# A change to a kernel

A Trainium2 kernel in Tile. Each change is traced through the code before it is run; then its result is given, and at the end why.

## The inputs

From the reference program:

~~~python
kernel_name = 'mk_conv_attn_hybrid_d4_conv_nchw96_3f3673'
~~~

The reference program's inputs, by name, type and shape:

~~~text
x: float32 [4, 96, 64, 64]
L0_conv_Win: float32 [192, 96]
L0_conv_conv_w: float32 [192, 1, 3, 3]
L0_conv_conv_b: float32 [192]
L0_conv_sel_w: float32 [4, 38, 192]
L0_conv_dt_w: float32 [4, 192, 6]
L0_conv_dt_b: float32 [4, 192]
L0_conv_A_logs: float32 [768, 16]
L0_conv_Ds: float32 [768]
L0_conv_ln_g: float32 [192]
L0_conv_ln_b: float32 [192]
L0_conv_Wout: float32 [96, 192]
L1_conv_w1: float32 [576, 96]
L1_conv_g1: float32 [576]
L1_conv_b1: float32 [576]
L1_conv_m1: float32 [576]
L1_conv_v1: float32 [576]
L1_conv_wd: float32 [576, 1, 3, 3]
L1_conv_gd: float32 [576]
L1_conv_bd: float32 [576]
L1_conv_md: float32 [576]
L1_conv_vd: float32 [576]
L1_conv_w2: float32 [96, 576]
L1_conv_g2: float32 [96]
L1_conv_b2: float32 [96]
L1_conv_m2: float32 [96]
L1_conv_v2: float32 [96]
L2_attn_w1: float32 [192, 96]
L2_attn_bn1_gamma: float32 [192]
L2_attn_bn1_beta: float32 [192]
L2_attn_bn1_mean: float32 [192]
L2_attn_bn1_var: float32 [192]
L2_attn_r: float32 [192, 192]
L2_attn_i: float32 [192, 192]
L2_attn_rb: float32 [192]
L2_attn_ib: float32 [192]
L2_attn_w2: float32 [96, 192]
L2_attn_bn2_gamma: float32 [96]
L2_attn_bn2_beta: float32 [96]
L2_attn_bn2_mean: float32 [96]
L2_attn_bn2_var: float32 [96]
L2_ffn_W1: float32 [384, 96]
L2_ffn_b1: float32 [384]
L2_ffn_W2: float32 [96, 384]
L2_ffn_b2: float32 [96]
L3_attn_Wqkv: float32 [96, 288]
L3_attn_bqkv: float32 [288]
L3_attn_Wff: float32 [96, 96]
L3_attn_bff: float32 [96]
L3_ffn_W1: float32 [384, 96]
L3_ffn_b1: float32 [384]
L3_ffn_W2: float32 [96, 384]
L3_ffn_b2: float32 [96]
~~~

## The kernel

This version passes the check below.

~~~python
from contextlib import ExitStack
import numpy as np
import concourse.bass as bass
import concourse.tile as tile
from concourse import mybir
from concourse._compat import with_exitstack
F32 = mybir.dt.float32
F16 = mybir.dt.float16
F8 = mybir.dt.float8e5
AF = mybir.ActivationFunctionType
ALU = mybir.AluOpType
AX = mybir.AxisListType
PSUM = bass.MemoryType.PSUM
B, C, H, W = 4, 96, 64, 64
L = H * W
K, NS, R, DI = 4, 16, 6, 192
NE = R + 2 * NS
HID, NT1 = 576, 5
FF = 4 * C
CH = 512
NCH = L // CH
RPC = CH // W
NTOK = L // 128
NI, NJ = DI // 32, NS // 4
POOL_C = (1, 3, 6, 8, 10, 13, 15, 18, 20, 22)
ROWB = 256
FRONT_WORK, TAIL_WORK, HEAD_WORK = 320.0, 1100.0, 230.0
ROWS1 = [128, 128, 128, 128, 64]
COLS = [
    ("convb_a", 1), ("convb_b", 1), ("ds_a", 4), ("ds_b", 4), ("one", 1),
    ("lng_a", 1), ("lng_b", 1), ("lnb_a", 1), ("lnb_b", 1), ("alog", 96),
    ("gd", 5), ("bd", 5), ("md", 5), ("vd", 5),
    ("wd", 45), ("g2", 1), ("b2", 1), ("m2", 1), ("v2", 1),
    ("bn2_g", 1), ("bn2_b", 1), ("bn2_m", 1), ("bn2_v", 1),
    ("f2_b1", 3), ("f2_b2", 1), ("f3_b1", 3), ("f3_b2", 1), ("bff", 1),
]
ROWS = [
    ("convw", 9 * DI), ("g1", HID), ("b1", HID), ("m1", HID), ("v1", HID), ("g2", C), ("v2", C),
    ("bn1_g", DI), ("bn1_b", DI), ("bn1_m", DI), ("bn1_v", DI), ("bn2_g", C), ("bn2_v", C),
    ("rd", DI), ("id", DI),
]
CST = [
    ("ident", 128), ("cen_a", ROWB), ("cen_b", ROWB), ("stack", 32), ("grp", C), ("mean_a", C), ("mean_b", C),
    ("cen", 128), ("mean", 128), ("r1", 128), ("r2", 128), ("mask", C),
]
def _offsets(fields):
    at, out = 0, {}
    for name, n in fields:
        out[name] = slice(at, at + n)
        at += n
    return out, at
COL, NCOL = _offsets(COLS)
ROW, NROW = _offsets(ROWS)
CS, NCS = _offsets(CST)
@with_exitstack
def hybrid_kernel(ctx: ExitStack, tc: tile.TileContext, a: dict):
    nc = tc.nc
    mm = nc.tensor.matmul
    act = nc.scalar.activation
    load = nc.sync.dma_start
    store = nc.sync.dma_start
    pool = lambda name, bufs=1, **kw: ctx.enter_context(tc.tile_pool(name=name, bufs=bufs, **kw))
    small = pool("small")
    psum = pool("psum", space=PSUM)
    dram1 = pool("dram1", space=bass.MemoryType.DRAM)
    dram2 = pool("dram2", bufs=2, space=bass.MemoryType.DRAM)
    BANKS = {"mm": 3, "da": 2, "h": 2, "y": 1}
    alone = []
    def bank(tag="mm"):
        if alone and tag == "mm":
            alone.append(alone.pop(0))
            tag = alone[-1]
        return psum.tile([128, CH], F32, name=f"ps_{tag}", tag=tag, bufs=BANKS[tag])
    tc.keep_in_program_order(nc.scalar.preload_act_table_set("natural_log_exp_and_others"))
    eps = small.tile([128, 1], F32, name="eps")
    nc.gpsimd.memset(eps, 1e-5)
    cols = small.tile([128, NCOL], F32, name="cols")
    load(cols, a["cols"])
    cst = small.tile([128, NCS], F32, name="cst")
    load(cst, a["cst"])
    def const(name, rows=slice(0, 128)):
        return cst[rows, CS[name]]
    def col(name, i=0, rows=slice(0, 128)):
        at = COL[name].start + i
        return cols[rows, at : at + 1]
    def load_row(pool, name, parts, out=None):
        t = pool.tile([parts, ROW[name].stop - ROW[name].start], F32, name=f"row_{name}") if out is None else out
        load(t, a["rows"][:, ROW[name]].partition_broadcast(parts))
        return t
    def rsqrt(out, var):
        act(out, var, AF.Ln, bias=eps[: out.shape[0]])
        act(out, out, AF.Exp, scale=-0.5)
    def bn_fold(pool, g, b, m, v, name):
        s = pool.tile(list(g.shape), F32, name=f"{name}_s")
        t = pool.tile(list(g.shape), F32, name=f"{name}_t")
        rsqrt(s, v)
        nc.vector.tensor_mul(s, s, g)
        nc.vector.tensor_mul(t, m, s)
        nc.vector.tensor_sub(t, b, t)
        return s, t
    def weight(name, shape, key=None):
        t = small.tile(shape, F32, name=name)
        load(t, a[key or name])
        return t
    sel = weight("sel", [128, 2, 2, 128])
    dtw = weight("dtw", [128, K, DI])
    w1 = weight("w1", [128, HID], "w1_t")
    w2 = weight("w2", [128, NT1, C], "w2_t")
    wkv = weight("wkv", [128, 2 * C])
    wq = weight("wq", [C, C + 1], "wq_t")
    wff = weight("wff", [C, C])
    wa2 = weight("wa2", [128, 2, C], "wa2_t")
    taps = small.tile([128, 9, DI], F32, name="taps")
    aneg = small.tile([128, 96], F32, name="aneg")
    ds_a = small.tile([128, 1], F32, name="ds_a")
    ds_b = small.tile([64, 1], F32, name="ds_b")
    wout_bias = small.tile([C, 1], F32, name="wout_bias")
    wc_a = small.tile([128, C], F32, name="wc_a")
    wc_b = small.tile([128, C], F32, name="wc_b")
    wa1 = small.tile([128, DI], F32, name="wa1")
    rdid = small.tile([128, DI], F32, name="rdid")
    rib = small.tile([128, DI], F32, name="rib")
    m2 = small.tile([128, C], F32, name="m2")
    diags = dram1.tile([128, NT1, 9, 128], F32, name="diags")
    ffn = []
    with tc.tile_pool(name="prep", bufs=1) as pp:
        win = pp.tile([128, DI], F32, name="win")
        load(win, a["win_t"])
        load_row(pp, "convw", 128, taps.rearrange("p t d -> p (t d)"))
        nc.vector.tensor_mul(taps, taps, win.unsqueeze(1).to_broadcast([128, 9, DI]))
        act(aneg, cols[:, COL["alog"]], AF.Exp)
        nc.vector.tensor_scalar(aneg, aneg, -1.0, None, ALU.mult)
        nc.vector.reduce_sum(ds_a, cols[:, COL["ds_a"]], axis=AX.X)
        nc.vector.reduce_sum(ds_b, cols[:64, COL["ds_b"]], axis=AX.X)
        wo_a = pp.tile([128, C], F32, name="wo_a")
        wo_b = pp.tile([64, C], F32, name="wo_b")
        load(wo_a, a["wout_t"][0:128])
        load(wo_b, a["wout_t"][128:DI])
        p = bank()
        mm(p[:C, 0:1], lhsT=wo_a, rhs=col("lnb_a"), start=True, stop=False)
        mm(p[:C, 0:1], lhsT=wo_b, rhs=col("lnb_b", rows=slice(0, 64)), start=False, stop=True)
        nc.vector.tensor_copy(wout_bias, p[:C, 0:1])
        nc.vector.tensor_scalar(wo_a, wo_a, col("lng_a"), None, ALU.mult)
        nc.vector.tensor_scalar(wo_b, wo_b, col("lng_b", rows=slice(0, 64)), None, ALU.mult)
        for wc, lo in ((wc_a, 0), (wc_b, 128)):
            p = bank()
            mm(p[:, :C], lhsT=const("cen_a")[:, lo : lo + 128], rhs=wo_a, start=True, stop=False)
            mm(p[:, :C], lhsT=const("cen_b", slice(0, 64))[:, lo : lo + 128], rhs=wo_b, start=False, stop=True)
            nc.vector.tensor_copy(wc, p[:, :C])
        s, t = bn_fold(pp, *(load_row(pp, n, C + 1) for n in ("g1", "b1", "m1", "v1")), "bn_1")
        nc.vector.tensor_mul(w1[:C], w1[:C], s[:C])
        nc.vector.tensor_copy(w1[C : C + 1], t[C : C + 1])
        sd, td = bn_fold(small, *(cols[:, COL[n]] for n in ("gd", "bd", "md", "vd")), "bn_d")
        _, t2 = bn_fold(small, *(cols[:C, COL[n]] for n in ("g2", "b2", "m2", "v2")), "bn_2")
        g2r, v2r = load_row(pp, "g2", 128), load_row(pp, "v2", 128)
        rsqrt(v2r, v2r)
        nc.vector.tensor_mul(v2r, v2r, g2r)
        nc.vector.tensor_mul(w2, w2, v2r.unsqueeze(1).to_broadcast([128, NT1, C]))
        for t in range(NT1):
            dg = pp.tile([128, 9, 128], F32, name="dg", bufs=2)
            wd = cols[:, COL["wd"].start + 9 * t : COL["wd"].start + 9 * t + 9]
            nc.vector.tensor_mul(
                dg, const("ident").unsqueeze(1).to_broadcast([128, 9, 128]),
                wd.unsqueeze(2).to_broadcast([128, 9, 128]),
            )
            store(diags[:, t], dg)
        load_row(small, "rd", 64, rdid[0:64])
        load_row(small, "id", 64, rdid[64:128])
        nc.gpsimd.memset(wa1, 0.0)
        w1t = pp.tile([C, DI], F32, name="w1t")
        load(w1t, a["wa1_t"])
        s, t = bn_fold(pp, *(load_row(pp, n, C + 1) for n in ("bn1_g", "bn1_b", "bn1_m", "bn1_v")), "bna")
        nc.vector.tensor_mul(wa1[0:C], w1t, s[0:C])
        nc.vector.tensor_copy(wa1[C : C + 1], t[C : C + 1])
        g, v = load_row(pp, "bn2_g", 128), load_row(pp, "bn2_v", 128)
        rsqrt(v, v)
        nc.vector.tensor_mul(v, v, g)
        nc.vector.tensor_mul(wa2, wa2, v.unsqueeze(1).to_broadcast([128, 2, C]))
        _, ta2 = bn_fold(small, *(cols[:C, COL[n]] for n in ("bn2_g", "bn2_b", "bn2_m", "bn2_v")), "bnb")
        for at in (0, 1):
            load(rib[64 * at : 64 * at + 1], a["rib"][at : at + 1])
            nc.vector.tensor_scalar(rib[64 * at : 64 * at + 1], rib[64 * at : 64 * at + 1], 64.0, None, ALU.mult)
        for n in ("f2", "f3"):
            wq1 = small.tile([128, FF], F8, name=f"{n}_w1q")
            wq2 = small.tile([128, 3, C], F8, name=f"{n}_w2q")
            bq = small.tile([128, 4], F32, name=f"{n}_bq")
            w1f = pp.tile([128, FF], F32, name="w1f")
            w2f = pp.tile([128, 3, C], F32, name="w2f")
            b8 = pp.tile([128, 4], F8, name="b8")
            load(w1f, a[f"{n}_w1_t"])
            load(w2f, a[f"{n}_w2_t"])
            nc.vector.tensor_copy(wq1, w1f, saturate=False)
            nc.vector.tensor_copy(wq2, w2f, saturate=False)
            at = COL[f"{n}_b1"].start
            nc.vector.tensor_copy(b8, cols[:, at : at + 4], saturate=False)
            nc.vector.tensor_copy(bq, b8)
            ffn.append((wq1, wq2, bq))
        nc.gpsimd.memset(m2, 0.0)
    sp = pool("scan", bufs=2)
    bp = pool("beside", bufs=2)
    xp = small.tile([128, H + 2, W + 2], F32, name="xp")
    nc.gpsimd.memset(xp, 0.0)
    nc.gpsimd.memset(xp[C : C + 1], 1.0)
    xn = xp[:, 1 : H + 1, 1 : W + 1]
    def xn_rows(c, rows=128):
        return xn[:rows, c * RPC : (c + 1) * RPC, :]
    def big(name):
        return bp.tile([128, 6144], F32, name=name, tag="big", bufs=2)
    def tmp(name):
        return bp.tile([128, CH], F32, name=name, tag="tmp", bufs=8)
    def images(name, shape, zero=None):
        out = []
        for i in range(2):
            t = dram1.tile(shape, F32, name=f"{name}{i}")
            if zero is not None:
                zero(t)
            out.append(t)
        return out
    def zero_rows(t):
        store(t[C:], a["zeros"][: 128 - C])
    def zero_chunks(t):
        store(t[:, DI:, :].rearrange("c p l -> p c l"), a["zeros"].rearrange("p (c l) -> p c l", c=NCH))
    d_delta = [images(f"delta{k}_", [NCH, DI, CH]) for k in range(K)]
    d_du = [images(f"du{k}_", [NCH, DI, CH]) for k in range(K)]
    d_bc = [images(f"bc{k}_", [NCH, 2 * NS, CH]) for k in range(K)]
    d_y = [images(f"y{o}_", [NCH, ROWB, CH], zero_chunks) for o in range(2)]
    d_x1 = images("x1_", [128, H + 2, W + 2], lambda t: store(t, a["padded"]))
    d_x2 = images("x2_", [128, L], zero_rows)
    d_x3 = images("x3_", [128, L], zero_rows)
    d_x4 = images("x4_", [128, L], zero_rows)
    def chunk(c):
        return slice(c * CH, (c + 1) * CH)
    def split(t):
        return t.rearrange("p (a b) -> p a b", a=RPC)
    def view(t, o, c):
        if o == 0:
            return split(t[:, chunk(c)])
        return t.rearrange("p (h w) -> p w h", h=H)[:, c * RPC : (c + 1) * RPC, :]
    def group_norm(b):
        xt = big("x")[:C, :L]
        for c in range(NCH):
            load(xt[:, chunk(c)], a["x"][b][:, chunk(c)])
        st = bp.tile([C, NCH, nc.vector.BN_STATS_DIM], F32, name="gn_st", bufs=1)
        for c in range(NCH):
            nc.vector.bn_stats(st[:, c, :], xt[:, chunk(c)])
            yield 1.2
        mv = bp.tile([C, 2], F32, name="gn_mv", bufs=1)
        nc.vector.bn_aggr(mv, st.rearrange("p c s -> p (c s)"))
        grp = const("grp", slice(0, C))
        gm = bp.tile([C, 4], F32, name="gn_g", bufs=1)
        p = bank()
        mm(p[:C, 0:1], lhsT=grp, rhs=mv[:, 0:1], start=True, stop=True)
        nc.vector.tensor_copy(gm[:, 0:1], p[:C, 0:1])
        nc.vector.tensor_sub(gm[:, 1:2], mv[:, 0:1], gm[:, 0:1])
        nc.vector.scalar_tensor_tensor(gm[:, 1:2], gm[:, 1:2], gm[:, 1:2], mv[:, 1:2], ALU.mult, ALU.add)
        p = bank()
        mm(p[:C, 0:1], lhsT=grp, rhs=gm[:, 1:2], start=True, stop=True)
        rsqrt(gm[:, 2:3], p[:C, 0:1])
        nc.vector.scalar_tensor_tensor(gm[:, 3:4], gm[:, 0:1], -1.0, gm[:, 2:3], ALU.mult, ALU.mult)
        for c in range(NCH):
            act(xp[:C, 1 + c * RPC : 1 + (c + 1) * RPC, 1 : W + 1], split(xt[:, chunk(c)]),
                AF.Identity, scale=gm[:, 2:3], bias=gm[:, 3:4])
            yield 1.2
    def input_conv(u):
        ua, ub = big("ua")[:, :L], big("ub")[:, :L]
        u[:] = [ua, ub]
        for c in range(0, NCH, 2):
            pa, pb = (bank(), bank()), bank()
            for t in range(9):
                dy, dx = divmod(t, 3)
                rhs = [xp[:, e * RPC + dy : e * RPC + dy + RPC, dx : dx + W] for e in (c, c + 1)]
                for e in (0, 1):
                    mm(pa[e], lhsT=taps[:, t, 0:128], rhs=rhs[e], start=t == 0, stop=t == 8)
                for e in (0, 1):
                    mm(pb[64 * e : 64 * e + 64], lhsT=taps[:, t, 128:DI], rhs=rhs[e], start=t == 0, stop=t == 8)
                yield 3.6
            for e in (0, 1):
                cs = chunk(c + e)
                act(ua[:, cs], pa[e], AF.Identity, bias=col("convb_a"))
                for dup in (0, 64):
                    act(ub[dup : dup + 64, cs], pb[64 * e : 64 * e + 64], AF.Identity,
                        bias=col("convb_b", rows=slice(64 * e, 64 * e + 64)))
        with tc.high_priority():
            act(ua, ua, AF.Silu)
            last = act(ub, ub, AF.Silu)
            with tc.issue_after(last.ins):
                nc.scalar.preload_act_table_set("natural_log_exp_and_others")
    def scan_inputs(b, u, o, c):
        ua, ub = u
        i = b % 2
        p = bank()
        mm(p, lhsT=sel[:, o, 0, :], rhs=view(ua, o, c), start=True, stop=False)
        mm(p, lhsT=sel[:, o, 1, :], rhs=view(ub, o, c), start=False, stop=True)
        xd = tmp("xd")
        act(xd, p, AF.Identity, bias=col("one"))
        yield 2.4
        for e in (0, 1):
            store(d_bc[o + 2 * e][i][c], xd[64 * e : 64 * e + 2 * NS])
        for part in range(3):
            p = bank()
            if part < 2:
                mm(p, lhsT=dtw[:, o + 2 * part, 0:128], rhs=xd, start=True, stop=True)
                at = [(slice(0, 128), o + 2 * part, slice(0, 128))]
            else:
                for e in (0, 1):
                    mm(p[64 * e : 64 * e + 64], lhsT=dtw[:, o + 2 * e, 128:DI], rhs=xd, start=True, stop=True)
                at = [(slice(64 * e, 64 * e + 64), o + 2 * e, slice(128, DI)) for e in (0, 1)]
            z = tmp("z")
            act(z, p, AF.Abs)
            act(z, z, AF.Exp, scale=-1.0)
            act(z, z, AF.Ln, bias=1.0)
            yield 1.2
            nc.vector.scalar_tensor_tensor(p, p, 0.0, z, ALU.max, ALU.add)
            g = tmp("g")
            nc.vector.tensor_mul(split(g), split(p), view(ub if part == 2 else ua, o, c))
            nc.scalar.copy(z, p)
            yield 1.2
            for rows, k, ch in at:
                store(d_delta[k][i][c][ch], z[rows])
                store(d_du[k][i][c][ch], g[rows])
    def skip_term(b, u):
        for c in range(NCH):
            for t, lo, d in ((u[0], 0, ds_a), (u[1], 128, ds_b)):
                m = d.shape[0]
                s = tmp("skip")
                act(s[:m], t[:m, chunk(c)], AF.Copy, scale=d)
                store(d_y[0][b % 2][c][lo : lo + m], s[:m])
                yield 0.7
    PASSES = ((0, 1, 2, 3), (4, 5))
    def scan(b, beside, work):
        owed = 0.0
        im = b % 2
        steps = [(k, n, NCH - 1 - n if k >= 2 else n) for k in range(K) for n in range(NCH)]
        def load_states(s, j):
            k, _, c = s["step"]
            for name, at in (("B", 4 * j), ("C", NS + 4 * j)):
                t = sp.tile([128, CH], F32, name=f"rep_{name}", bufs=5)
                load(t, d_bc[k][im][c][at : at + 4].unsqueeze(0).to_broadcast([32, 4, CH]))
                s[name][j] = t
        def load_channels(s, i):
            k, _, c = s["step"]
            for name, of in (("d", d_delta), ("g", d_du)):
                t = sp.tile([128, CH], F32, name=f"rep_{name}", bufs=6)
                load(t, of[k][im][c][32 * i : 32 * i + 32].unsqueeze(1).to_broadcast([32, 4, CH]))
                s[name][i] = t
        def fresh(at):
            return {"step": steps[at], "B": {}, "C": {}, "d": {}, "g": {}}
        cur = fresh(0)
        for i in range(NI):
            load_channels(cur, i)
        for j in range(NJ):
            load_states(cur, j)
        before = None
        for at, (k, n, c) in enumerate(steps):
            nxt = fresh(at + 1) if at + 1 < len(steps) else None
            if nxt is not None:
                load_states(nxt, 0)
            order = slice(None, None, -1) if k >= 2 else slice(None)
            end = 0 if k >= 2 else CH - 1
            after = sp.tile([128, NI * NJ], F32, name="state") if n < NCH - 1 else None
            dest = d_y[k % 2][im][c]
            t = 0
            for chans in PASSES:
                rows = 32 * len(chans)
                yt = sp.tile([128, CH], F32, name="yt")
                here = dest[32 * chans[0] : 32 * chans[0] + rows]
                if k != 1:
                    load(yt[:rows], here)
                y = bank("y")
                for j in range(NJ):
                    hcs = []
                    for i in chans:
                        pool_c = t in POOL_C
                        av = (k * NI + i) * NJ + j
                        da = bank("da")
                        act(da, cur["d"][i], AF.Exp, scale=aneg[:, av : av + 1])
                        db = sp.tile([128, CH], F32, name="db", bufs=3)
                        nc.gpsimd.tensor_mul(db, cur["g"][i], cur["B"][j])
                        h = sp.tile([128, CH], F32, name="hs") if pool_c else bank("h")
                        nc.vector.tensor_tensor_scan(
                            h[:, order], da[:, order], db[:, order],
                            0.0 if n == 0 else before[:, t : t + 1], ALU.mult, ALU.add,
                        )
                        if after is not None:
                            nc.scalar.copy(after[:, t : t + 1], h[:, end : end + 1])
                        hc = sp.tile([128, CH], F32, name="hc", bufs=7)
                        (nc.gpsimd if pool_c else nc.vector).tensor_mul(hc, h, cur["C"][j])
                        hcs.append((i % 4, hc))
                        if nxt is not None and j == NJ - 1:
                            load_channels(nxt, i)
                        t += 1
                        owed += work / (len(steps) * NI * NJ)
                        while owed > 0.0:
                            owed -= next(beside, 1e9)
                    with ExitStack() as behind:
                        for q, hc in reversed(hcs):
                            m = mm(y[32 * q : 32 * q + 32], lhsT=const("stack"), rhs=hc,
                                   start=j == 0, stop=j == NJ - 1)
                            behind.enter_context(tc.issue_after(m.ins))
                    if nxt is not None and len(chans) == 2 and j < NJ - 1:
                        load_states(nxt, j + 1)
                if k == 1:
                    nc.scalar.copy(yt[:rows], y[:rows])
                else:
                    nc.vector.tensor_add(yt[:rows], yt[:rows], y[:rows])
                store(here, yt[:rows])
            before = after
            cur = nxt
    def scan_output(b):
        im = b % 2
        ya, yb = big("ya")[:, :L], big("yb")[:, :L]
        for t, lo in ((ya, 0), (yb, 128)):
            load(t.rearrange("p (c l) -> p c l", c=NCH), d_y[1][im][:, lo : lo + 128, :].rearrange("c p l -> p c l"))
        for c in range(NCH):
            y = []
            for t, lo in ((ya, 0), (yb, 128)):
                s = tmp("yrow")
                load(s, d_y[0][im][c][lo : lo + 128])
                p = bank()
                mm(split(p), lhsT=const("ident"),
                   rhs=t.rearrange("p (w h) -> p h w", h=H)[:, c * RPC : (c + 1) * RPC, :], start=True, stop=True)
                yield 1.2
                nc.vector.tensor_add(s, s, p)
                y.append(s)
            q = []
            for lo in (0, 128):
                p = bank()
                mm(p, lhsT=const("cen_a")[:, lo : lo + 128], rhs=y[0], start=True, stop=False)
                mm(p, lhsT=const("cen_b")[:, lo : lo + 128], rhs=y[1], start=False, stop=True)
                s = tmp("sq")
                act(s, p, AF.Square)
                q.append(s)
                yield 2.4
            v = bank()
            mm(v[:C], lhsT=const("mean_a"), rhs=q[0], start=True, stop=False)
            mm(v[:C], lhsT=const("mean_b"), rhs=q[1], start=False, stop=True)
            r = tmp("r")
            rsqrt(r[:C], v[:C])
            po = bank()
            mm(po[:C], lhsT=wc_a, rhs=y[0], start=True, stop=False)
            mm(po[:C], lhsT=wc_b, rhs=y[1], start=False, stop=True)
            yield 4.8
            nc.vector.tensor_mul(r[:C], r[:C], po[:C])
            x = tmp("xc")
            load(x[:C], a["x"][b][:, chunk(c)])
            nc.vector.scalar_tensor_tensor(x[:C], r[:C], wout_bias, x[:C], ALU.add, ALU.add)
            store(d_x1[im][:C, 1 + c * RPC : 1 + (c + 1) * RPC, 1 : W + 1], split(x[:C]))
    def conv_block(b):
        im = b % 2
        diag = big("diag")[:, : NT1 * 9 * 128].rearrange("p (t n m) -> p t n m", t=NT1, n=9)
        load(diag, diags)
        for c in range(NCH):
            xin = bp.tile([128, RPC + 2, W + 2], F32, name="xin")
            load(xin, d_x1[im][:, c * RPC : (c + 1) * RPC + 2, :])
            h1 = big("h1")[:, : NT1 * (RPC + 2) * (W + 2)].rearrange("p (t h w) -> p t h w", t=NT1, h=RPC + 2)
            h2 = []
            for t, rows in enumerate(ROWS1):
                for half in (slice(0, 5), slice(5, 10)):
                    p = bank()[:rows, : 5 * (W + 2)].rearrange("p (a b) -> p a b", a=5)
                    mm(p, lhsT=w1[:, t * 128 : t * 128 + rows], rhs=xin[:, half, :], start=True, stop=True)
                    act(h1[:rows, t, half, :], p, AF.Relu)
                    yield 0.8
                def tap(i):
                    dy, dx = divmod(i, 3)
                    return h1[:rows, t, dy : dy + RPC, dx : dx + W]
                if alone and t in (1, 3):
                    p = tmp("acc")
                    acc = split(p[:rows])
                    nc.vector.tensor_scalar(acc, tap(0), col("wd", 9 * t, slice(0, rows)), None, ALU.mult)
                    for i in range(1, 9):
                        nc.vector.scalar_tensor_tensor(
                            acc, tap(i), col("wd", 9 * t + i, slice(0, rows)), acc, ALU.mult, ALU.add
                        )
                else:
                    p = bank()
                    for i in range(9):
                        mm(p[:rows], lhsT=diag[:rows, t, i, :rows], rhs=tap(i), start=i == 0, stop=i == 8)
                        if i % 3 == 2:
                            yield 3.6
                h = tmp("h2")
                act(h[:rows], p[:rows], AF.Relu, bias=td[:rows, t : t + 1], scale=sd[:rows, t : t + 1])
                h2.append(h)
            po = bank()
            for t, rows in enumerate(ROWS1):
                mm(po[:C], lhsT=w2[:rows, t, :], rhs=h2[t][:rows], start=t == 0, stop=t == NT1 - 1)
            yield 6.0
            o = tmp("o")
            nc.vector.scalar_tensor_tensor(
                split(o[:C]), split(po[:C]), t2, xin[:C, 1 : RPC + 1, 1 : W + 1], ALU.add, ALU.add
            )
            store(d_x2[im][:C, chunk(c)], o[:C])
    def layer_norm(x, out, rows=128):
        p = bank()
        mm(p, lhsT=const("cen"), rhs=x, start=True, stop=True)
        r = tmp("r")
        act(r, p, AF.Square)
        yield 1.2
        v = bank()
        mm(v, lhsT=const("mean"), rhs=r, start=True, stop=True)
        rsqrt(r, v)
        yield 1.2
        if out.dtype == F8:
            nc.vector.tensor_tensor(out, r, p, ALU.mult, saturate=False)
        else:
            nc.vector.tensor_mul(out, split(r[:rows]), split(p[:rows]))
    def feed_forward(x, weights):
        wq1, wq2, bq = weights
        xq = bp.tile([128, CH], F8, name="xq")
        yield from layer_norm(x, xq)
        hq = bp.tile([128, 3, CH], F8, name="hq", bufs=1)
        for m in range(3):
            p = bank()
            mm(p, lhsT=wq1[:, m * 128 : (m + 1) * 128], rhs=xq, start=True, stop=True)
            acc = bp.tile([128, CH], F16, name="acc16")
            nc.scalar.copy(acc, p)
            yield 1.2
            nc.vector.tensor_scalar(acc, acc, bq[:, m : m + 1], 0.0, ALU.add, ALU.max)
            nc.scalar.activation(hq[:, m, :], acc, AF.Copy, saturate=False)
        p = bank()
        for m in range(3):
            mm(p[:C], lhsT=wq2[:, m, :], rhs=hq[:, m, :], start=m == 0, stop=m == 2)
        acc = bp.tile([128, CH], F16, name="acc16")
        nc.scalar.copy(acc[:C], p[:C])
        yield 1.2
        nc.vector.tensor_scalar(acc[:C], acc[:C], bq[:C, 3:4], None, ALU.add)
        nc.vector.tensor_add(x[:C], x[:C], acc[:C])
    def load_x(src, c):
        x = tmp("xc")
        load(x, src[:, chunk(c)])
        return x
    def spectral(b, then):
        im = b % 2
        for c in range(NCH):
            yield from layer_norm(load_x(d_x2[im], c), xn_rows(c, C), C)
        tok = xn.rearrange("p a b -> p b a")
        for hh in range(2):
            hs = slice(hh * C, (hh + 1) * C)
            d = big("d").rearrange("p (h n) -> p h n", h=C)
            for g in range(16):
                p = bank()
                for e in range(4):
                    for s in (0, 64):
                        mm(p[s : s + 64, e * C : (e + 1) * C], lhsT=tok[:, g * 4 + e, :], rhs=wa1[:, hs],
                           start=True, stop=True)
                yield 1.5
                nc.vector.scalar_tensor_tensor(
                    d[:, :, g * 4 : g * 4 + 4].rearrange("p h n -> p n h"),
                    p[:, : 4 * C].rearrange("p (n h) -> p n h", n=4), 0.0,
                    rdid[:, hs].unsqueeze(1).to_broadcast([128, 4, C]), ALU.max, ALU.mult,
                )
                if g == 0:
                    for at in (0, 64):
                        one = d[at : at + 1, :, 0]
                        nc.vector.tensor_add(one, one, rib[at : at + 1, hs])
            z = big("z").rearrange("p (k h) -> p k h", k=64)
            for g in range(C // 8):
                p = bank()
                for e in range(8):
                    for s in (0, 64):
                        mm(p[s : s + 64, e * 64 : (e + 1) * 64], lhsT=d[:, g * 8 + e, :],
                           rhs=const("r1")[:, s : s + 64], start=True, stop=True)
                yield 2.0
                nc.scalar.copy(z[:, :, g * 8 : g * 8 + 8].rearrange("p k h -> p h k"),
                               p.rearrange("p (h k) -> p h k", h=8))
            f = big("f").rearrange("p (h k) -> p h k", h=C)
            for g in range(16):
                tab = bp.tile([128, 4, 128], F32, name="tab", tag="tab", bufs=3)
                load(tab, a["etab"][:, g * 4 : g * 4 + 4, :])
                p = bank()
                for e in range(4):
                    mm(p[:, e * C : (e + 1) * C], lhsT=tab[:, e, :], rhs=z[:, g * 4 + e, :], start=True, stop=True)
                yield 2.0
                act(f[:, :, g * 4 : g * 4 + 4].rearrange("p h k -> p k h"),
                    p[:, : 4 * C].rearrange("p (k h) -> p k h", k=4), AF.Relu)
            v = big("v").rearrange("p (n h) -> p n h", n=64)
            for g in range(C // 8):
                p = bank()
                for e in range(8):
                    for s in (0, 64):
                        mm(p[s : s + 64, e * 64 : (e + 1) * 64], lhsT=f[:, g * 8 + e, :],
                           rhs=const("r2")[:, s : s + 64], start=True, stop=True)
                yield 2.0
                nc.scalar.copy(v[:, :, g * 8 : g * 8 + 8].rearrange("p n h -> p h n"),
                               p.rearrange("p (h n) -> p h n", h=8))
            yf = big("y")[:, :L]
            y = yf.rearrange("p (a b) -> p a b", a=64)
            load(yf[C:], a["zeros"][: 128 - C])
            for g in range(8):
                tab = bp.tile([128, 8, 64], F32, name="tab", tag="tab", bufs=3)
                load(tab, a["gtab"][:, g * 8 : g * 8 + 8, :])
                p = bank()
                for e in range(8):
                    mm(p[:C, e * 64 : (e + 1) * 64], lhsT=v[:, g * 8 + e, :], rhs=tab[:, e, :], start=True, stop=True)
                yield 2.0
                nc.scalar.copy(y[:C, :, g * 8 : g * 8 + 8].rearrange("p a b -> p b a"),
                               p[:C].rearrange("p (b a) -> p b a", b=8))
            for c in range(NCH):
                x = load_x(d_x2[im] if hh == 0 else d_x3[im], c)
                p = bank()
                mm(p[:C], lhsT=wa2[:, hh, :], rhs=yf[:, chunk(c)], start=True, stop=True)
                yield 1.2
                nc.vector.scalar_tensor_tensor(x[:C], p[:C], ta2 if hh == 0 else 0.0, x[:C], ALU.add, ALU.add)
                if hh == 0:
                    store(d_x3[im][:C, chunk(c)], x[:C])
                else:
                    yield from then(c, x)
    def layers_2_and_3(b):
        im = b % 2
        vk = bp.tile([C, C], F32, name="vk", bufs=1)
        def layer_2_ffn_and_keys(c, x):
            yield from feed_forward(x, ffn[0])
            store(d_x4[im][:C, chunk(c)], x[:C])
            yield from layer_norm(x, xn_rows(c, C), C)
            kvs = []
            for t in range(CH // 128):
                at = c * RPC + t * 2
                p = bank()
                for e in (0, 1):
                    mm(p[64 * e : 64 * e + 64, : 2 * C], lhsT=xn[:, at + e, :], rhs=wkv, start=True, stop=True)
                kv = bp.tile([128, 2 * C], F32, name="kv", bufs=4)
                nc.scalar.copy(kv, p[:, : 2 * C])
                kvs.append(kv)
                yield 1.0
            pg = bank()
            for t, kv in enumerate(kvs):
                mm(pg[:C, :C], lhsT=kv[:, C : 2 * C], rhs=kv[:, :C], start=t == 0, stop=t == len(kvs) - 1)
            yield 1.0
            if c == 0:
                nc.vector.tensor_copy(vk, pg[:C, :C])
            else:
                nc.vector.tensor_add(vk, vk, pg[:C, :C])
        yield from spectral(b, layer_2_ffn_and_keys)
        nc.vector.tensor_mul(vk, vk, const("mask", slice(0, C)))
        p = bank()
        mm(p[:C, :C], lhsT=vk, rhs=wff, start=True, stop=True)
        m1 = bp.tile([C, C], F32, name="m1", bufs=1)
        nc.vector.tensor_copy(m1, p[:C, :C])
        p = bank()
        mm(p[: C + 1, :C], lhsT=wq, rhs=m1, start=True, stop=True)
        nc.vector.tensor_copy(m2[: C + 1], p[: C + 1, :C])
        for c in range(NCH):
            x = load_x(d_x4[im], c)
            p = bank()
            mm(p[:C], lhsT=m2, rhs=xn_rows(c), start=True, stop=True)
            nc.vector.scalar_tensor_tensor(
                x[:C], p[:C], col("bff", rows=slice(0, C)), x[:C], ALU.add, ALU.add
            )
            yield from feed_forward(x, ffn[1])
            store(a["out"][b][:, chunk(c)], x[:C])
    def front(b):
        u = []
        yield from group_norm(b)
        yield from input_conv(u)
        yield from skip_term(b, u)
        for o in range(2):
            for c in range(NCH):
                yield from scan_inputs(b, u, o, c)
    def tail(b):
        yield from conv_block(b)
        yield from layers_2_and_3(b)
    def run(stage):
        for _ in stage:
            pass
    def stages(*which):
        for s in which:
            yield from s
    first = front(0)
    done = 0.0
    while done < HEAD_WORK:
        done += next(first)
    for b in range(B):
        beside, work = [], 0.0
        if b == 0:
            beside.append(first)
            work += FRONT_WORK - HEAD_WORK
        else:
            beside.append(scan_output(b - 1))
        if b + 1 < B:
            beside.append(front(b + 1))
            work += FRONT_WORK
        if b > 0:
            beside.append(tail(b - 1))
            work += TAIL_WORK
        beside = stages(*beside)
        scan(b, beside, work)
        run(beside)
    alone += ["mm", "da", "mm", "h", "mm", "da", "h", "y"]
    run(scan_output(B - 1))
    run(tail(B - 1))
def _constants():
    f = np.float32
    i64 = np.arange(64)
    def pack(fields, width, values):
        out = np.zeros((128, width), f)
        for name, v in values.items():
            s = fields[name]
            out[: v.shape[0], s] = v
        return out
    cen = np.eye(DI) - 1.0 / DI
    th = 2 * np.pi * np.outer(i64, i64) / 64
    c, s = np.cos(th), np.sin(th)
    r1 = np.block([[c, -s], [s, c]])
    r2 = np.block([[c, s], [-s, c]])
    padded = np.zeros((128, H + 2, W + 2), f)
    padded[C, 1:-1, 1:-1] = 1.0
    wide = np.pad(cen, ((0, 0), (0, ROWB - DI)))
    cst = pack(CS, NCS, {
        "ident": np.eye(128), "cen_a": wide[:128], "cen_b": wide[128:],
        "stack": np.repeat(np.eye(32), 4, 0),
        "grp": np.kron(np.eye(32), np.full((3, 3), 1.0 / 3.0)),
        "mean_a": np.full((128, C), 1.0 / DI), "mean_b": np.full((64, C), 1.0 / DI),
        "cen": np.pad(np.eye(C) - 1.0 / C, (0, 128 - C)), "mean": np.pad(np.full((C, C), 1.0 / C), (0, 128 - C)),
        "r1": r1, "r2": r2, "mask": np.kron(np.eye(6), np.full((16, 16), 0.25)),
    })
    phi = 2 * np.pi * (i64[:, None, None] * i64[None, :, None] / 4096 + i64[:, None, None] * i64[None, None, :] / 64)
    c, s = np.cos(phi) / 64, np.sin(phi) / 64
    etab = np.concatenate([np.concatenate([c, -s], 2), np.concatenate([s, c], 2)], 0)
    gtab = np.concatenate([c, -s], 0)
    return {"cst": cst, "etab": etab.astype(f), "gtab": gtab.astype(f), "zeros": np.zeros((64, L), f), "padded": padded}
def _layout(v):
    def column(x):
        x = np.asarray(x)
        x = x.reshape(x.shape[0], -1)
        return np.pad(x, ((0, 128 - x.shape[0]), (0, 0)))
    def tiles(x, n):
        x = np.asarray(x)
        x = np.pad(x, [(0, n * 128 - x.shape[0])] + [(0, 0)] * (x.ndim - 1))
        return np.moveaxis(x.reshape(n, 128, *x.shape[1:]), 0, 1)
    def rows128(x, first=0):
        return np.pad(x, [(first, 128 - first - x.shape[0])] + [(0, 0)] * (x.ndim - 1))
    l0 = {k[8:]: np.asarray(x) for k, x in v.items() if k.startswith("L0_conv_")}
    l1 = {k[8:]: np.asarray(x) for k, x in v.items() if k.startswith("L1_conv_")}
    l2 = {k[8:]: np.asarray(x) for k, x in v.items() if k.startswith("L2_attn_")}
    l3 = {k[8:]: np.asarray(x) for k, x in v.items() if k.startswith("L3_attn_")}
    ff = {"f2": {k[7:]: np.asarray(x) for k, x in v.items() if k.startswith("L2_ffn_")},
          "f3": {k[7:]: np.asarray(x) for k, x in v.items() if k.startswith("L3_ffn_")}}
    ds = l0["Ds"].reshape(K, DI).T
    one = np.zeros(128, np.float32)
    one[[38, 102]] = 1.0
    cols = {
        "convb_a": l0["conv_b"][:128], "convb_b": np.tile(l0["conv_b"][128:], 2), "one": one,
        "ds_a": ds[:128], "ds_b": ds[128:],
        "lng_a": l0["ln_g"][:128], "lng_b": l0["ln_g"][128:],
        "lnb_a": l0["ln_b"][:128], "lnb_b": l0["ln_b"][128:],
        "alog": l0["A_logs"].reshape(K, NI, 32, NJ, 4).transpose(2, 4, 0, 1, 3).reshape(128, 96),
        "wd": tiles(l1["wd"].reshape(HID, 9), NT1),
        "bn2_g": l2["bn2_gamma"], "bn2_b": l2["bn2_beta"], "bn2_m": l2["bn2_mean"], "bn2_v": l2["bn2_var"],
        "bff": l3["bff"],
    }
    for n in ("gd", "bd", "md", "vd"):
        cols[n] = tiles(l1[n], NT1)
    for n in ("g2", "b2", "m2", "v2"):
        cols[n] = l1[n]
    for n, w in ff.items():
        cols[f"{n}_b1"] = tiles(w["b1"], 3)
        cols[f"{n}_b2"] = w["b2"]
    rows = {
        "convw": l0["conv_w"].reshape(DI, 9).T, "g1": l1["g1"], "b1": l1["b1"], "m1": l1["m1"], "v1": l1["v1"], "g2": l1["g2"], "v2": l1["v2"],
        "bn1_g": l2["bn1_gamma"], "bn1_b": l2["bn1_beta"], "bn1_m": l2["bn1_mean"], "bn1_v": l2["bn1_var"],
        "bn2_g": l2["bn2_gamma"], "bn2_v": l2["bn2_var"],
        "rd": np.diagonal(l2["r"]), "id": np.diagonal(l2["i"]),
    }
    selw = np.roll(l0["sel_w"], -R, 1).transpose(2, 0, 1)
    dt = np.concatenate([l0["dt_w"].transpose(2, 0, 1), l0["dt_b"][None]], 0)
    sel = np.zeros((128, 2, 2, 128), np.float32)
    dtw = np.zeros((128, K, DI), np.float32)
    for k in range(K):
        at = 64 * (k // 2)
        sel[:, k % 2, 0, at : at + NE] = selw[:128, k]
        sel[:64, k % 2, 1, at : at + NE] = selw[128:, k]
        dtw[at + 2 * NS : at + NE + 1, k] = dt[:, k]
    wqkv, bqkv = l3["Wqkv"], l3["bqkv"]
    out = {
        "x": np.asarray(v["x"]).reshape(B, C, L),
        "cols": np.concatenate([column(cols[n]) for n, _ in COLS], 1),
        "rows": np.concatenate([np.asarray(rows[n]).reshape(1, -1) for n, _ in ROWS], 1),
        "win_t": rows128(l0["Win"].T),
        "sel": sel, "dtw": dtw,
        "wout_t": l0["Wout"].T,
        "w1_t": rows128(l1["w1"].T), "w2_t": tiles(l1["w2"].T, NT1),
        "wa1_t": l2["w1"].T, "wa2_t": rows128(l2["w2"].T.reshape(2, C, C).transpose(1, 0, 2)),
        "rib": np.stack([l2["rb"], l2["ib"]]),
        "wkv": rows128(np.concatenate([wqkv[:, C:], bqkv[None, C:]], 0)),
        "wq_t": np.concatenate([wqkv[:, :C], bqkv[None, :C]], 0).T,
        "wff": l3["Wff"],
    }
    for n, w in ff.items():
        out[f"{n}_w1_t"] = rows128(w["W1"].T)
        out[f"{n}_w2_t"] = tiles(w["W2"].T, 3)
    out.update(_constants())
    return {k: np.ascontiguousarray(x) for k, x in out.items()}
def kernel(**inputs):
    import concourse.bacc as bacc
    from concourse.bass_utils import run_bass_kernel_spmd
    arrays = _layout(inputs)
    nc = bacc.Bacc("TRN2", target_bir_lowering=False, num_devices=1)
    a = {
        n: nc.dram_tensor(f"in_{n}", x.shape, mybir.dt.from_np(x.dtype), kind="ExternalInput").ap()
        for n, x in arrays.items()
    }
    a["out"] = nc.dram_tensor("out", (B, C, L), F32, kind="ExternalOutput").ap()
    with tile.TileContext(nc) as tc:
        hybrid_kernel(tc, a)
    r = run_bass_kernel_spmd(nc, [{f"in_{n}": x for n, x in arrays.items()}], core_ids=[0])
    return r.results[0]["out"].reshape(B, C, H, W)
~~~

## The check

Each version is built for the chip and then run in the instruction-level simulator with its race detector on. The run must end, and the outputs must be finite and agree with the reference within bounds. A version can fail by a data race, a semaphore race, a deadlock, NaN or inf, wrong values, a read of memory that it has not written, or a refusal by the build. The simulator fills memory that was never written with NaN and refuses most reads of bytes that still belong to an earlier tile. Tile gives a tile its slot at its first write; tiles of one tag take their slots in the order in which the code first writes them, while other ready work may be reordered; a deadlock over slots is found when the kernel is built.

## Change 1, to the kernel above

~~~diff
--- before.py
+++ after.py
@@ -24,13 +24,13 @@
 NI, NJ = DI // 32, NS // 4
 POOL_C = (1, 3, 6, 8, 10, 13, 15, 18, 20, 22)
 ROWB = 256
-FRONT_WORK, TAIL_WORK, HEAD_WORK = 320.0, 1100.0, 230.0
-ROWS1 = [128, 128, 128, 128, 64]
+FRONT_WORK, TAIL_WORK, HEAD_WORK = 320.0, 850.0, 230.0
+NQ, NG, NPAIR = 4, HID // 32, H // 2
 COLS = [
     ("convb_a", 1), ("convb_b", 1), ("ds_a", 4), ("ds_b", 4), ("one", 1),
     ("lng_a", 1), ("lng_b", 1), ("lnb_a", 1), ("lnb_b", 1), ("alog", 96),
     ("gd", 5), ("bd", 5), ("md", 5), ("vd", 5),
-    ("wd", 45), ("g2", 1), ("b2", 1), ("m2", 1), ("v2", 1),
+    ("wd", 6 * NG), ("g2", 1), ("b2", 1), ("m2", 1), ("v2", 1),
     ("bn2_g", 1), ("bn2_b", 1), ("bn2_m", 1), ("bn2_v", 1),
     ("f2_b1", 3), ("f2_b2", 1), ("f3_b1", 3), ("f3_b2", 1), ("bff", 1),
 ]
@@ -40,7 +40,7 @@
     ("rd", DI), ("id", DI),
 ]
 CST = [
-    ("ident", 128), ("cen_a", ROWB), ("cen_b", ROWB), ("stack", 32), ("grp", C), ("mean_a", C), ("mean_b", C),
+    ("ident", 128), ("cen_a", ROWB), ("cen_b", ROWB), ("stack", 32), ("diag", 32), ("grp", C), ("mean_a", C), ("mean_b", C),
     ("cen", 128), ("mean", 128), ("r1", 128), ("r2", 128), ("mask", C),
 ]
 def _offsets(fields):
@@ -105,7 +105,7 @@
     sel = weight("sel", [128, 2, 2, 128])
     dtw = weight("dtw", [128, K, DI])
     w1 = weight("w1", [128, HID], "w1_t")
-    w2 = weight("w2", [128, NT1, C], "w2_t")
+    w2 = weight("w2", [128, NT1 + 1, C], "w2_t")
     wkv = weight("wkv", [128, 2 * C])
     wq = weight("wq", [C, C + 1], "wq_t")
     wff = weight("wff", [C, C])
@@ -121,7 +121,7 @@
     rdid = small.tile([128, DI], F32, name="rdid")
     rib = small.tile([128, DI], F32, name="rib")
     m2 = small.tile([128, C], F32, name="m2")
-    diags = dram1.tile([128, NT1, 9, 128], F32, name="diags")
+    diags = dram1.tile([128, 6 * NG, 32], F32, name="diags")
     ffn = []
     with tc.tile_pool(name="prep", bufs=1) as pp:
         win = pp.tile([128, DI], F32, name="win")
@@ -155,15 +155,16 @@
         g2r, v2r = load_row(pp, "g2", 128), load_row(pp, "v2", 128)
         rsqrt(v2r, v2r)
         nc.vector.tensor_mul(v2r, v2r, g2r)
-        nc.vector.tensor_mul(w2, w2, v2r.unsqueeze(1).to_broadcast([128, NT1, C]))
-        for t in range(NT1):
-            dg = pp.tile([128, 9, 128], F32, name="dg", bufs=2)
-            wd = cols[:, COL["wd"].start + 9 * t : COL["wd"].start + 9 * t + 9]
+        nc.vector.tensor_mul(w2, w2, v2r.unsqueeze(1).to_broadcast([128, NT1 + 1, C]))
+        for part in range(3):
+            n = 2 * NG
+            dg = pp.tile([128, n, 32], F32, name="dg", bufs=2)
+            at = COL["wd"].start + n * part
             nc.vector.tensor_mul(
-                dg, const("ident").unsqueeze(1).to_broadcast([128, 9, 128]),
-                wd.unsqueeze(2).to_broadcast([128, 9, 128]),
+                dg, const("diag").unsqueeze(1).to_broadcast([128, n, 32]),
+                cols[:, at : at + n].unsqueeze(2).to_broadcast([128, n, 32]),
             )
-            store(diags[:, t], dg)
+            store(diags[:, n * part : n * part + n, :], dg)
         load_row(small, "rd", 64, rdid[0:64])
         load_row(small, "id", 64, rdid[64:128])
         nc.gpsimd.memset(wa1, 0.0)
@@ -237,12 +238,14 @@
             return split(t[:, chunk(c)])
         return t.rearrange("p (h w) -> p w h", h=H)[:, c * RPC : (c + 1) * RPC, :]
     def group_norm(b):
-        xt = big("x")[:C, :L]
-        for c in range(NCH):
-            load(xt[:, chunk(c)], a["x"][b][:, chunk(c)])
+        def chunks():
+            for c in range(NCH):
+                t = tmp("x")[:C]
+                load(t, a["x"][b][:, chunk(c)])
+                yield c, t
         st = bp.tile([C, NCH, nc.vector.BN_STATS_DIM], F32, name="gn_st", bufs=1)
-        for c in range(NCH):
-            nc.vector.bn_stats(st[:, c, :], xt[:, chunk(c)])
+        for c, t in chunks():
+            nc.vector.bn_stats(st[:, c, :], t)
             yield 1.2
         mv = bp.tile([C, 2], F32, name="gn_mv", bufs=1)
         nc.vector.bn_aggr(mv, st.rearrange("p c s -> p (c s)"))
@@ -257,8 +260,8 @@
         mm(p[:C, 0:1], lhsT=grp, rhs=gm[:, 1:2], start=True, stop=True)
         rsqrt(gm[:, 2:3], p[:C, 0:1])
         nc.vector.scalar_tensor_tensor(gm[:, 3:4], gm[:, 0:1], -1.0, gm[:, 2:3], ALU.mult, ALU.mult)
-        for c in range(NCH):
-            act(xp[:C, 1 + c * RPC : 1 + (c + 1) * RPC, 1 : W + 1], split(xt[:, chunk(c)]),
+        for c, t in chunks():
+            act(xp[:C, 1 + c * RPC : 1 + (c + 1) * RPC, 1 : W + 1], split(t),
                 AF.Identity, scale=gm[:, 2:3], bias=gm[:, 3:4])
             yield 1.2
     def input_conv(u):
@@ -447,48 +450,61 @@
             store(d_x1[im][:C, 1 + c * RPC : 1 + (c + 1) * RPC, 1 : W + 1], split(x[:C]))
     def conv_block(b):
         im = b % 2
-        diag = big("diag")[:, : NT1 * 9 * 128].rearrange("p (t n m) -> p t n m", t=NT1, n=9)
-        load(diag, diags)
-        for c in range(NCH):
-            xin = bp.tile([128, RPC + 2, W + 2], F32, name="xin")
-            load(xin, d_x1[im][:, c * RPC : (c + 1) * RPC + 2, :])
-            h1 = big("h1")[:, : NT1 * (RPC + 2) * (W + 2)].rearrange("p (t h w) -> p t h w", t=NT1, h=RPC + 2)
+        wd = big("wd")[:, : 6 * NG * 32].rearrange("p (g o x m) -> p g o x m", g=NG, o=2, x=3)
+        load(wd.rearrange("p g o x m -> p (g o x) m"), diags)
+        ring = big("h1")[:, : 11 * 8 * (W + 2)].rearrange("p (s r w) -> p s r w", s=11, r=8)
+        for edge in (0, W + 1):
+            nc.vector.memset(ring[:, :, :, edge : edge + 1], 0.0)
+        quads = [list(range(q, min(q + 4, NG))) for q in range(0, NG, 4)]
+        slot = 0
+        for c in range(4):
+            xin = bp.tile([128, 18, W + 2], F32, name="xin")
+            load(xin, d_x1[im][:, 16 * c : 16 * c + 18, :])
+            def hidden(g):
+                nonlocal slot
+                p = bank()
+                for r in range(4):
+                    mm(p[32 * r : 32 * r + 32], lhsT=w1[:, 32 * g : 32 * g + 32], rhs=xin[:, r : r + 15 : 2, 1 : W + 1],
+                       start=True, stop=True)
+                h = ring[:, slot % 11]
+                slot += 1
+                act(h[:, :, 1 : W + 1], split(p), AF.Relu)
+                return h
             h2 = []
-            for t, rows in enumerate(ROWS1):
-                for half in (slice(0, 5), slice(5, 10)):
-                    p = bank()[:rows, : 5 * (W + 2)].rearrange("p (a b) -> p a b", a=5)
-                    mm(p, lhsT=w1[:, t * 128 : t * 128 + rows], rhs=xin[:, half, :], start=True, stop=True)
-                    act(h1[:rows, t, half, :], p, AF.Relu)
-                    yield 0.8
-                def tap(i):
-                    dy, dx = divmod(i, 3)
-                    return h1[:rows, t, dy : dy + RPC, dx : dx + W]
-                if alone and t in (1, 3):
-                    p = tmp("acc")
-                    acc = split(p[:rows])
-                    nc.vector.tensor_scalar(acc, tap(0), col("wd", 9 * t, slice(0, rows)), None, ALU.mult)
-                    for i in range(1, 9):
-                        nc.vector.scalar_tensor_tensor(
-                            acc, tap(i), col("wd", 9 * t + i, slice(0, rows)), acc, ALU.mult, ALU.add
-                        )
-                else:
+            ready = [hidden(g) for g in quads[0]]
+            yield 4.8
+            for q, groups in enumerate(quads):
+                coming = list(quads[q + 1]) if q + 1 < len(quads) else []
+                here, ready = ready, []
+                for out in ((0, 1) if len(groups) == 4 else (0,)):
+                    where = [(i, out) for i in range(4)] if len(groups) == 4 else [(i, o) for o in (0, 1) for i in (0, 1)]
+                    for _ in range(2):
+                        if coming:
+                            ready.append(hidden(coming.pop(0)))
                     p = bank()
-                    for i in range(9):
-                        mm(p[:rows], lhsT=diag[:rows, t, i, :rows], rhs=tap(i), start=i == 0, stop=i == 8)
-                        if i % 3 == 2:
-                            yield 3.6
-                h = tmp("h2")
-                act(h[:rows], p[:rows], AF.Relu, bias=td[:rows, t : t + 1], scale=sd[:rows, t : t + 1])
-                h2.append(h)
-            po = bank()
-            for t, rows in enumerate(ROWS1):
-                mm(po[:C], lhsT=w2[:rows, t, :], rhs=h2[t][:rows], start=t == 0, stop=t == NT1 - 1)
-            yield 6.0
-            o = tmp("o")
-            nc.vector.scalar_tensor_tensor(
-                split(o[:C]), split(po[:C]), t2, xin[:C, 1 : RPC + 1, 1 : W + 1], ALU.add, ALU.add
-            )
-            store(d_x2[im][:C, chunk(c)], o[:C])
+                    for dx in range(3):
+                        for n, (i, o) in enumerate(where):
+                            mm(p[32 * n : 32 * n + 32], lhsT=wd[:, groups[i], o, dx, :], rhs=here[i][:, :, dx : dx + W],
+                               start=dx == 0, stop=dx == 2)
+                    h = tmp("h2")
+                    act(h, p, AF.Relu, bias=td[:, q : q + 1], scale=sd[:, q : q + 1])
+                    h2.append(h)
+                    yield 6.0
+            o = [tmp("o"), tmp("o")]
+            for out in (0, 1):
+                po = bank()
+                for q in range(NQ):
+                    mm(po[:C], lhsT=w2[:, q, :], rhs=h2[2 * q + out], start=q == 0, stop=False)
+                mm(po[:C], lhsT=w2[:, NQ + out, :], rhs=h2[2 * NQ], start=False, stop=True)
+                yield 6.0
+                for half in (0, 1):
+                    nc.vector.scalar_tensor_tensor(
+                        o[half].rearrange("p (r o w) -> p r o w", o=2, w=W)[:C, :, out, :],
+                        split(po[:C])[:, 4 * half : 4 * half + 4, :], t2,
+                        xin[:C, 8 * half + 1 + out : 8 * half + 8 + out : 2, 1 : W + 1], ALU.add, ALU.add,
+                    )
+            for half in (0, 1):
+                store(d_x2[im][:C, chunk(2 * c + half)], o[half][:C])
     def layer_norm(x, out, rows=128):
         p = bank()
         mm(p, lhsT=const("cen"), rhs=x, start=True, stop=True)
@@ -706,7 +722,7 @@
     wide = np.pad(cen, ((0, 0), (0, ROWB - DI)))
     cst = pack(CS, NCS, {
         "ident": np.eye(128), "cen_a": wide[:128], "cen_b": wide[128:],
-        "stack": np.repeat(np.eye(32), 4, 0),
+        "stack": np.repeat(np.eye(32), 4, 0), "diag": np.tile(np.eye(32), (4, 1)),
         "grp": np.kron(np.eye(32), np.full((3, 3), 1.0 / 3.0)),
         "mean_a": np.full((128, C), 1.0 / DI), "mean_b": np.full((64, C), 1.0 / DI),
         "cen": np.pad(np.eye(C) - 1.0 / C, (0, 128 - C)), "mean": np.pad(np.full((C, C), 1.0 / C), (0, 128 - C)),
@@ -737,18 +753,22 @@
     ds = l0["Ds"].reshape(K, DI).T
     one = np.zeros(128, np.float32)
     one[[38, 102]] = 1.0
+    wd = np.zeros((4, 32, NG, 2, 3), np.float32)
+    for o in (0, 1):
+        wd[o : o + 3, :, :, o] = l1["wd"].reshape(NG, 32, 3, 3).transpose(2, 1, 0, 3)
+    w2 = tiles(l1["w2"].T, NT1)
     cols = {
         "convb_a": l0["conv_b"][:128], "convb_b": np.tile(l0["conv_b"][128:], 2), "one": one,
         "ds_a": ds[:128], "ds_b": ds[128:],
         "lng_a": l0["ln_g"][:128], "lng_b": l0["ln_g"][128:],
         "lnb_a": l0["ln_b"][:128], "lnb_b": l0["ln_b"][128:],
         "alog": l0["A_logs"].reshape(K, NI, 32, NJ, 4).transpose(2, 4, 0, 1, 3).reshape(128, 96),
-        "wd": tiles(l1["wd"].reshape(HID, 9), NT1),
+        "wd": wd.reshape(128, -1),
         "bn2_g": l2["bn2_gamma"], "bn2_b": l2["bn2_beta"], "bn2_m": l2["bn2_mean"], "bn2_v": l2["bn2_var"],
         "bff": l3["bff"],
     }
     for n in ("gd", "bd", "md", "vd"):
-        cols[n] = tiles(l1[n], NT1)
+        cols[n] = np.concatenate([tiles(l1[n], NT1)[:, :NQ], np.tile(l1[n][128 * NQ :], 2)[:, None]], 1)
     for n in ("g2", "b2", "m2", "v2"):
         cols[n] = l1[n]
     for n, w in ff.items():
@@ -777,7 +797,7 @@
         "win_t": rows128(l0["Win"].T),
         "sel": sel, "dtw": dtw,
         "wout_t": l0["Wout"].T,
-        "w1_t": rows128(l1["w1"].T), "w2_t": tiles(l1["w2"].T, NT1),
+        "w1_t": rows128(l1["w1"].T), "w2_t": np.concatenate([w2, np.roll(w2[:, NQ:], 64, 0)], 1),
         "wa1_t": l2["w1"].T, "wa2_t": rows128(l2["w2"].T.reshape(2, C, C).transpose(1, 0, 2)),
         "rib": np.stack([l2["rb"], l2["ib"]]),
         "wkv": rows128(np.concatenate([wqkv[:, C:], bqkv[None, C:]], 0)),
~~~

### Trace

1. The hunks, in order.
 - Constants: `TAIL_WORK` is 850, `NQ, NG, NPAIR` = 4, 18, 32, and `ROWS1` goes.
 - `cols`: "wd" grows from 45 to 108 columns.
 - `cst`: "diag" adds 32 columns.
 - `w2` becomes [128, 6, 96]. DRAM `diags` becomes [128, 108, 32].
 - Prep: `dg` is built in three parts.
 - `group_norm`: x moves from one `big` tile to `tmp` chunks, loaded twice.
 - `conv_block`: rewritten with `wd` and `ring` in tag `big`, an `xin` of 18 rows, nine `h2` tiles and two `o` tiles in tag `tmp`, and banks in tag `mm`.
 - Host packing of wd, the gd group, w2 and diag.

2. Prep. `dg` is 36*32*4 = 4608 bytes, equal to the old 9*128*4. Parts 0, 1, 2 store columns 0:36, 36:72, 72:108, so `diags` is fully written. The later load views `wd` as "p (g o x) m" = [128, 108, 32]. Host `wd.reshape(128, -1)` gives partition 32r+ch and column 6g+3o+dx, which matches "(g o x m)". The assignment `wd[o : o + 3, :, :, o]` has shape (3, 32, 18, 3), as does `transpose(2, 1, 0, 3)`.

3. `group_norm`. Each chunk is loaded into a `tmp` slot and read by one instruction, `bn_stats` or `act`. Nothing holds eight of them, and the second pass reloads the same input. Every byte read is [:C] and was loaded, so this closes.

4. `hidden`, r = 0 and r = 3. `xin[:, 0:15:2]` is rows 0..14 and `xin[:, 3:18:2]` is rows 3..17, eight rows each and inside 18. At c=3 the load is rows 48:66 of 66. Outputs are [32, 512] at partitions 0, 32, 64, 96, each with `start=True`. The Trainium skill's PSUM page makes the zero region bank × quadrant, so the four starts do not clear one another. Padding rows carry 0 in row C as well, so relu gives 0; the edge columns come from the two memsets.

5. Ring. 11*8*66 = 5808 of 6144 columns, and `wd` takes 3456. Slots run modulo 11 while at most `here` (4) and `ready` (4) are live. At a reuse the old reader is tracked inside the same tile, and edges 0 and 65 are never overwritten by the `1 : W + 1` write. Both `big` slots are held for the whole block. The earlier ua, ub or ya, yb belong to stages already traced to their last read, and `group_norm` no longer asks for one. No cycle arises.

6. Depthwise. Quads are 4, 4, 4, 4, 2 groups. For a full quad, n = i gives channels 128q+32i. Output row 2s+o needs r = o+dy, which is where the weights lie. Interleaved quadrants each start at dx == 0 and stay independent. For the last quad, `where` gives (0,0), (1,0), (0,1), (1,1): partitions 0–63 are row 0 and 64–127 row 1. The gd group's last column is tiled twice, and rolled `w2[:, 5]` selects the upper half. Values agree.

7. Nine `h2` tiles in eight slots: does `h2[8]` deadlock? Its act needs the slot of `h2[0]`, whose only reader is the `po` matmul with out=0, q=0. That matmul needs `h2[0]`, `w2` and a bank, but not `h2[8]`. Only the bank feeding `h2[8]` is held, and tag `mm` has three. With `alone` the next call takes the adjacent tag, whose older readers are done. The matmul is ready and may be scheduled ahead of the act, so the slot frees. The `o` tiles then take slots freed by out=0's reads. Closed by `rhs=h2[2 * q + out]`.

8. Output. For half=1, out=1, xin rows 10:17:2 are 10, 12, 14, 16, four rows, matching po rows 4:8 and o's [C, 4, 64]. Both outs fill each `o` before its store. One PSUM input and one SBUF input is legal for VectorE.

9. Space, in bytes per partition, with tiles padded to 32.
 - `small`: cols 1024, cst 1600*4 = 6400, sel 2048, dtw 3072, w1 2304, w2 2304, wkv 768, wq 416, wff 384, wa2 768, taps 6912, aneg 384, wc_a/b 768, wa1/rdid/rib 2304, m2 384: 30240. The fp8 weights and bq give 2*(384+288+32) = 1408, xp 17440, and ten tiny tiles 320. Sum 49408.
 - `scan`: 22 rep tiles, 2 yt, 3 db, 2 hs, 7 hc = 36*2048 = 73728, plus state 192: 73920.
 - `beside`: big 49152, tmp 16384, tab 6144, xin 2*4768 = 9536, xq 1024, hq 1536, acc16 2048, kv 3072, vk and m1 768, and gn tiles 192+32+32 with a six-wide bn_stats record: 89920.
 - Total 213248.

10. The limit. The Trainium skill's SBUF page gives 224 KiB less 16 KiB of descriptor scratch, about 208 KiB = 212992. The total is 256 bytes above it. The old version had xin 2*2656, cols 800, w2 1920 and cst 6272, which is 208288 and fits. `prep` is closed before `scan` and `beside` open, so it adds nothing to the peak. Unpadded sizes would come to about 212850, just under, so the finding rests on the 32-byte padding and on the limit being exactly 208 KiB.

11. Weighing. Shapes, values, PSUM quadrants and slot order all close; the `h2` ring of nine in eight closes through the early `po` read. What remains is the pool total, pushed up chiefly by `xin = bp.tile([128, 18, W + 2]`, at two buffers. If the limit binds as counted, the build is likely to refuse for space before anything runs; the margin is narrow enough that a pass stays quite possible.

Verdict before the run: the build refuses it (chance of passing: 46 in 100).

### Result

The version was refused by the build.

~~~text
ValueError: Not enough space for pool "beside" with 87.8125 kb per partition, max_allocated=0 in MemoryType.SB. There was 87.40625 kb per partition left
  Pool allocated at kernel.py:62
  line 823, in kernel: hybrid_kernel(tc, a)
~~~

## Trying a fix

Steps 9 to 11 found this. The message's 87.8125 kb is step 9's 89920 bytes for `beside`; 87.40625 kb left is 89504, so 416 are missing. The 18-row `xin`, twice 4768 bytes, is the largest growth there; one buffer supplies ten times the shortfall.

~~~diff
--- before.py
+++ after.py
@@ -459,5 +459,5 @@
         slot = 0
         for c in range(4):
-            xin = bp.tile([128, 18, W + 2], F32, name="xin")
+            xin = bp.tile([128, 18, W + 2], F32, name="xin", bufs=1)
             load(xin, d_x1[im][:, 16 * c : 16 * c + 18, :])
             def hidden(g):
~~~

`beside` falls by 4768 bytes to 85152, which leaves 4352 of the 89504 free. The load of the next `xin` now waits for the last residual read of the present one, and all of those reads come earlier in the code, so no cycle forms. The refusal hid any later fault: nine `h2` tiles in eight `tmp` slots still rest on the early `po` matmul, and the new convolution's values are unrun. A pass is likely. Chance of passing: 84 in 100.

The patched version passed the check.

The run confirms that the pools now fit and that `h2` does not deadlock; the patched version was not run on a chip. The patch cures the fault. It gives up the overlap of the next `xin` load with the present chunk. "ten times the shortfall" is loose: 4768 is over eleven times 416. Another place to mend is `cols`: "alog" and "wd" are read only while "prep" is open, and moving both there would save 800 bytes.

## Why change 1 failed

The rule that decides the case comes from the message: a pool must fit in the space that the pools opened before it leave. `small` and `scan` are opened earlier, so the last pool is the one refused.

What protected these lines before was a margin of 4544 bytes. The change adds 4960 per partition: 4224 in `xin`, 384 in `w2`, 224 in `cols` and 128 in `cst`. The 32-byte padding fits the message's request.

On a chip. The build refuses this version, so no program exists and nothing reaches a chip.

The trace in hindsight. The forecast before the first run was right, and step 9 decided it: its sum for "beside" is the message's figure to the byte.

Step 10 is false in "The total is 256 bytes above it": the shortfall is 416. With the trace's 49408 and 73920 for the earlier pools, 212992 would leave 89664, but the message leaves 89504. The 160 bytes between have no printed owner, so the limit of exactly 212992 was a guess, as step 10 half admits. Step 10 is also false where it rests the finding on the 32-byte padding and on an exact limit of 208 KiB. Counted with the trace's own sums the pools had 49408 + 73920 + 89504 = 212832 bytes, and its unpadded sum of about 212850 is not under that either.

The nine `h2` tiles in eight slots of step 7 stand in the patched version too, and it passed, so they do not deadlock.

To carry over. When a change enlarges a double-buffered tile or a constant table in a kernel near the SBUF limit, add up every pool open at the same time in padded bytes, and treat a margin of a few hundred bytes as uncertain. A second buffer can be given up where the space is short and no two tiles of the tag must be live together, and data needed only in setup can go in a pool that closes before the peak.
